# A change to a kernel

A Trainium2 kernel in raw Bass. Each change is traced through the code before it is run; then its result is given, and at the end why.

## The inputs

From the reference program:

~~~python
kernel_name = 'mk_conv_attn_hybrid_d2_conv_nchw384_r4_ec6125'
~~~

The reference program's inputs, by name, type and shape:

~~~text
x: float32 [16, 96, 16, 16]
L0_conv_weight_coord: float32 [1, 4, 2]
L0_conv_radius: float32 [1, 4, 1, 1]
L0_conv_weights: float32 [1, 96, 4]
L1_attn_w_attn: float32 [96, 288]
L1_attn_w_proj: float32 [96, 96]
L1_ffn_W1: float32 [384, 96]
L1_ffn_b1: float32 [384]
L1_ffn_W2: float32 [96, 384]
L1_ffn_b2: float32 [96]
~~~

## The kernel

This version passes the check below. Parts that the changes do not touch are left out, as marked.

~~~python
from contextlib import ExitStack
import numpy as np
import concourse.bass as bass
from concourse import mybir
F32 = mybir.dt.float32
BF16 = mybir.dt.bfloat16
ALU = mybir.AluOpType
ACT = mybir.ActivationFunctionType
AX = mybir.AxisListType
ds = bass.ds
P = 128
B, C, SIDE = 16, 96, 16
T = SIDE * SIDE
NT = T // P
HEADS = 6
HD = C // HEADS
KSIZE = 11
POINTS = 4
PAIRS = B // 2
HID = 4 * C
HC = HID // P
QGROUPS = 5
GB = B // QGROUPS
GT = GB * T
HALF = GT // 2
# ... lines 26 to 31 left out
KROWS = len(SLOTS) * HD
GN_COLS = [slice(0, 4), slice(4, B)]
LN2_COLS = [slice(g * GB * NT, min(g + 2, QGROUPS) * GB * NT) for g in range(0, QGROUPS, 2)]
RING = 6
def shape_constants():
# ... lines 37 to 47 left out
    inv = (1.0 / np.float32(10000.0) ** (np.arange(0, HD, 2, dtype=np.float32) / np.float32(HD))).astype(np.float32)
    ang = np.repeat(np.arange(T, dtype=np.float32)[:, None] * inv[None], 2, axis=1)
    sign = np.where(np.arange(HD) % 2 == 0, -1.0, 1.0).astype(np.float32)
    lay = lambda t: np.tile(t.reshape(NT, P, 1, HD), (1, 1, 2 * HEADS, 1)).transpose(1, 0, 2, 3).reshape(P, -1)
# ... lines 52 to 57 left out
N_ROPE = NT * 2 * C
O_COS, O_SIN, O_SAME = N_GRID, N_GRID + N_ROPE, N_GRID + 2 * N_ROPE
N_CONST = O_SAME + C
def build(nc, x, weight_coord, radius, conv_w, w_attn, w_proj, w1, b1, w2, b2, const, out):
    x_v = x.rearrange("b c h w -> c b (h w)")
    out_v = out.rearrange("b c h w -> c b (h w)")
    with ExitStack() as ctx:
        def sb(name, shape, dt=F32):
            return ctx.enter_context(nc.sbuf_tensor(name, shape, dt))
        def sem(name):
            return ctx.enter_context(nc.semaphore(name))
        x_ring = sb("x_ring", [C, 2, 2, T])
        xn_ring = sb("xn_ring", [C, 2, 2, T])
        tok = sb("tok", [P, B, NT, C])
        xs_ring = sb("xs_ring", [P, 2, POINTS, NT, 2, C])
        toep = sb("toep", [P, POINTS, NT, SIDE, SIDE])
# ... lines 74 to 80 stand in the diff
        ident = sb("ident", [P, P])
        ident16 = sb("ident16", [P, P], BF16)
        mask = sb("mask", [P, P])
        mask16 = sb("mask16", [P, P], BF16)
        ones = sb("ones", [P, P])
        mhalf = sb("mhalf", [P, B * NT])
        gn_st = sb("gn_st", [C, B, 6])
        gn_mv = sb("gn_mv", [C, B, 2])
# ... lines 89 to 94 stand in the diff
        ln_rstd = sb("ln_rstd", [P, 2, 4])
        xl_ring = sb("xl_ring", [P, 2, 4, C])
# ... lines 97 to 105 stand in the diff
        v_all = sb("v_all", [P, B, NT, C])
        stack = sb("stack", [P, RING, HEADS, 2, T], BF16)
        x_all = stack[0:C, :, :, :, :].rearrange("p r h s n -> p (r h s n)").bitcast(F32)[:, 0:B * T]
# ... lines 109 to 114 stand in the diff
        rsum = sb("rsum", [P, NT * HEADS])
        o_norm = sb("o_norm", [P, NT, C])
        ot_ring = sb("ot_ring", [C, 2, T])
        ln2_st = sb("ln2_st", [P, B * NT, 6])
        ln2_mean = sb("ln2_mean", [P, B * NT])
        ln2_tmp = sb("ln2_tmp", [P, 3, B * NT])
# ... lines 121 to 151 left out
        bank = ctx.enter_context(nc.psum_tensor("bank", [P, 8, 512], F32))
        s_xall = [sem(f"s_xall{i}") for i in range(4)]
        s_small = sem("s_small")
        s_weights = sem("s_weights")
        s_xr = [sem(f"s_xr{i}") for i in range(2)]
        s_zero = sem("s_zero")
        s_ident = sem("s_ident")
        s_setup = sem("s_setup")
        s_id16 = sem("s_id16")
# ... lines 161 to 166 stand in the diff
        s_gvar = sem("s_gvar")
        s_grid = sem("s_grid")
        s_kones = sem("s_kones")
        s_cone = sem("s_cone")
        s_toep = sem("s_toep")
        s_gst = sem("s_gst")
# ... lines 173 to 175 left out
        s_grstd = sem("s_grstd")
# ... lines 177 to 184 left out
        s_xn = sem("s_xn")
        s_xnt = sem("s_xnt")
# ... lines 187 to 192 left out
        s_lnrstd = sem("s_lnrstd")
        s_xl = sem("s_xl")
        s_xlt = sem("s_xlt")
# ... lines 196 to 199 left out
        s_rcos = sem("s_rcos")
        s_rsin = sem("s_rsin")
        s_rope = sem("s_rope")
        s_qkt = sem("s_qkt")
# ... lines 204 to 262 left out
        def wait(eng, semaphore, count):
            if isinstance(count, int) and count <= 0:
                return
            eng.wait_ge(semaphore, count)
        def wait_apart(eng, semaphore, count):
            if not isinstance(count, int):
                eng.compute_val(count)
            eng.wait_ge(s_ident, 1)
            wait(eng, semaphore, count)
# ... lines 272 to 283 stand in the diff
            sp.dma_start(x_all[:, 0:4, :], x_v[:, 0:4, :]).then_inc(s_xall[0], 16)
            sp.dma_start(cst[:, 0:N_GRID], const[:, 0:N_GRID]).then_inc(s_small, 16)
            sp.dma_start(cst[:, O_SAME:N_CONST], const[:, O_SAME:N_CONST]).then_inc(s_same, 16)
            sp.dma_start(x_all[:, 8:12, :], x_v[:, 8:12, :]).then_inc(s_xall[2], 16)
            for k in range(2):
                sp.dma_start(x_ring[:, k, :, :], x_v[:, 2 * k:2 * k + 2, :]).then_inc(s_xr[k], 16)
            sp.dma_start(cst[:, O_COS:O_SAME], const[:, O_COS:O_SAME]).then_inc(s_ropet, 16)
            sp.dma_start(wa[:], w_attn).then_inc(s_weights, 16)
            sp.dma_start(wp[:], w_proj).then_inc(s_weights, 16)
            def load_x(i, n0):
                wait(sp, s_cv, n0 - 1 + 2 * i)
                b = 2 * n0 + 4 * i
                sp.dma_start(x_ring[:, n0 % 2, :, :], x_v[:, ds(b, 2), :]).then_inc(s_xr[n0 % 2], 16)
            with sp.Fori(0, PAIRS // 2 - 1) as i:
                for u in range(2):
                    load_x(i, 2 + u)
            sp.wait_ge(s_xn, PAIRS)
            def stack_image(i, n0):
                b, slot = n0 + RING * i, n0 % RING
                for r, (kp, qp) in enumerate(SLOTS):
                    q_part = parts[0:C, ds((b * 6 + qp) * T, T)]
                    src = bass.AP(q_part.tensor, q_part.offset, [q_part.ap[0], [(3 + kp - qp) * T, 2], [1, T]])
                    dst = stack[r * HD:(r + 1) * HD, slot, :, :, :].rearrange("d h s n -> d (h s n)")
                    sp.dma_start(dst, src).then_inc(s_stack[slot], 16)
            def stack_ready(i, n0):
# ... lines 309 to 312 left out
                wait(sp, s_sk, HEADS * (b - RING + 2))
            def max_row(i, n0):
                b, slot = n0 + RING * i, n0 % RING
                wait(sp, s_mtc, b + 1)
                for t in range(NT):
                    sp.dma_start(stack[KROWS:KROWS + 1, slot, :, 0, t * P:(t + 1) * P],
                                 nmax_t[t * HEADS:(t + 1) * HEADS, n0 % 2, :]).then_inc(s_mrow[slot], 16)
# ... lines 320 to 327 left out
            run(sp, step_b, start=4, first=4, unroll=RING, laps=2, last=B)
# ... lines 329 to 341 left out
        def _(pool):
            nc.gpsimd.memset(ident[:], 0.0)
# ... lines 344 to 346 left out
            nc.gpsimd.affine_select(out=ident[:], in_=ident[:], compare_op=ALU.not_equal, fill=1.0, base=0,
                                    pattern=[[-1, P]], channel_multiplier=1).then_inc(s_ident, 1)
# ... lines 349 to 353 left out
            def gn_rstds(k):
                cols = GN_COLS[k]
                pool.wait_ge(s_gvar, k + 1)
                nc.gpsimd.tensor_tensor(gn_rstd[:, cols], gn_tmp[:, 2, cols], mhalf[0:C, cols],
                                        ALU.pow).then_inc(s_grstd, 1)
            gn_rstds(0)
            pool.wait_ge(s_grstd, 1)
            nc.gpsimd.memset(stack[KROWS:KROWS + 1, :, :, 1, :].rearrange("o r h n -> o (r h) n"), 1.0).then_inc(s_kones, 1)
# ... lines 362 to 382 stand in the diff
                nc.gpsimd.tensor_tensor(parts_v[:, ds(2 * b, 2), 2, :], rest_ring[:, u], parts_v[:, ds(2 * b, 2), 1, :],
                                        ALU.subtract).then_inc(s_p2, 1)
            def ln_rstds(i, n0):
                wait(pool, s_lnvar, n0 + 2 * i + 1)
                nc.gpsimd.tensor_tensor(ln_rstd[:, n0 % 2, :], ln_var[:, n0 % 2, :], mhalf[:, 0:4],
                                        ALU.pow).then_inc(s_lnrstd, 1)
            pool.wait_ge(s_ropet, 16)
            def step_a(i, n0):
# ... lines 391 to 401 stand in the diff
                for hp in range(3):
                    wait_apart(pool, s_exp, HEADS * (n0 + RING * i) + 2 * (hp + 1))
                    v = pt_ring[:, n0 % 2, 2 * hp:2 * hp + 2, 0:2 * P]
# ... lines 405 to 416 stand in the diff
            third(0, PAIRS - 1, 1)
            step_b(0, 1)
            run(pool, step_b, **BB)
            def second_rstd(k):
                cols = LN2_COLS[k]
                pool.wait_ge(s_l2var, k + 1)
                nc.gpsimd.tensor_tensor(ln2_rstd[:, cols], ln2_var[:, cols], mhalf[:, cols],
                                        ALU.pow).then_inc(s_l2rstd, 1)
            def second_norm(g):
                pool.wait_ge(s_l2rstd, g // 2 + 1)
                wait(pool, s_x2t, 2 * (g - 1))
                cols = slice(GB * NT * g, GB * NT * (g + 1))
                t_g = tok[:, GB * g:GB * (g + 1), :, :].rearrange("p b t c -> p (b t) c")
                nc.gpsimd.tensor_tensor(x2_ring[:, g % 2], t_g, ln2_mean[:, cols].unsqueeze(2).broadcast_to(
                    [P, GB * NT, C]), ALU.subtract).then_inc(s_x2m, 1)
                pool.wait_ge(s_x2m, g + 1)
                nc.gpsimd.tensor_tensor(x2_ring[:, g % 2], x2_ring[:, g % 2], ln2_rstd[:, cols].unsqueeze(
                    2).broadcast_to([P, GB * NT, C]), ALU.mult).then_inc(s_x2, 1)
# ... lines 435 to 438 left out
            for n in range(QGROUPS):
                if n + 1 < QGROUPS:
                    second_norm(n + 1)
                if n < 2:
                    second_rstd(n + 1)
        @block.scalar
# ... lines 445 to 451 stand in the diff
            act.dma_start(w1_in[:], w1.rearrange("(c p) k -> p c k", p=P)).then_inc(s_weights, 16)
# ... lines 453 to 462 stand in the diff
            nc.scalar.copy(w2_b[:].rearrange("p k c -> p (k c)"), bank[:, 7, 0:HC * C]).then_inc(s_wcopy, 1)
            def qkv_out(i, n0, u):
                b = 2 * (n0 + 2 * i) + u
                wait(act, s_qkv, b + 1)
                wait(act, s_rope, b - 1)
                nc.scalar.copy(qk_ring[:, u, :].rearrange("p (t c) -> p t c", t=NT),
                               bank[:, 5:7, 0:2 * C]).then_inc(s_qk, 1)
                nc.scalar.copy(v_all[:, ds(b, 1), :, :].rearrange("p o t c -> p (o t) c"),
                               bank[:, 5:7, 2 * C:3 * C]).then_inc(s_vc, 1)
            def first_parts(i, n0, u):
                b = 2 * (n0 + 2 * i) + u
# ... lines 474 to 479 stand in the diff
                wait(act, s_qkv, 2 * q - 2)
                nc.scalar.copy(lt_ring[:, n0 % 2, :], bank[0:C, 4, :]).then_inc(s_lt, 1)
            def step_a(i, n0):
# ... lines 483 to 489 stand in the diff
                nc.scalar.copy(tok[:, ds(2 * j, 2), :, :],
                               bank[:, 2 + n0 % 2, 0:NT * 2 * C].rearrange("p (t b c) -> p b t c", t=NT, b=2)
                               ).then_inc(s_tok, 1)
                if n0 >= 2:
# ... lines 494 to 500 stand in the diff
                prev = (n0 - 2) % RING
                wait(act, s_mrow[prev], 16 * NT * ((n0 - 2) // RING + i + 1))
                nc.scalar.copy(nmax_t[:, n0 % 2, :], bank[0:NT * HEADS, 2, 3 * P:4 * P]).then_inc(s_mtc, 1)
            def step_b(i, n0):
                b = n0 + RING * i
                s = n0 % 2
                def exps(hp):
                    for h in (2 * hp, 2 * hp + 1):
                        act.wait_ge(s_sk, HEADS * b + h + 1)
                        wait(act, s_pv, b - 1)
                        nc.scalar.activation(pt_ring[:, s, h, :], bank[:, 3 + h % 2, 0:T + P], ACT.Exp,
                                             scale=float(HD) ** -0.5).then_inc(s_exp, 1)
# ... lines 513 to 516 left out
                if n0 >= 2:
                    wait(act, s_ont, b - 1)
                    wait(act, s_proj, b - 2)
                    nc.scalar.copy(ot_ring[:, s, :], bank[0:C, 6, 0:T]).then_inc(s_ontc, 1)
                if n0 < B:
                    nc.scalar.copy(v_ring[:, s, :, :, 0:HD].rearrange("p t h d -> p (t h) d"),
                                   v_all[:, ds(b, 1), :, :].rearrange("p o t (h d) -> p (o t h) d", d=HD)
                                   ).then_inc(s_v, 1)
                if 1 <= n0 <= B:
                    wait(act, s_pv, b)
                    wait(act, s_otr, b - 2)
                    nc.scalar.copy(o_ring[:, 1 - s, :], bank[0:C, 7, :]).then_inc(s_o, 1)
                if n0 < B:
# ... lines 530 to 535 stand in the diff
            max_out(0, 0)
            first_parts(0, PAIRS - 2, 1)
            qkv_out(0, PAIRS - 1, 1)
            first_parts(0, PAIRS - 1, 0)
            act.wait_ge(s_wcen, 2)
            nc.scalar.activation(w1_b[:, 0:QGROUPS * W1_ROWS], w1_b[:, 0:QGROUPS * W1_ROWS], ACT.Sign)
            nc.scalar.activation(w2_b[:, :, 0:QGROUPS * W2_ROWS], w2_b[:, :, 0:QGROUPS * W2_ROWS],
# ... lines 543 to 547 left out
            run(act, step_b, **BB)
            def channel_major(g):
                for half in range(2):
                    act.wait_ge(s_x2t, 2 * g + half + 1)
                    wait(act, s_f1, 2 * HC * (g - 1))
                    nc.scalar.copy(x2t_ring[:, g % 2, half * HALF:(half + 1) * HALF],
                                   bank[0:C, 0, 0:HALF]).then_inc(s_x2c, 1)
            def hidden(g, r):
                act.wait_ge(s_f1, 2 * HC * g + r + 1)
                wait(act, s_h, 2 * (g - 1))
                nc.scalar.activation(y1_ring[:, g % 2, r * HALF:(r + 1) * HALF], bank[:, 1 + (2 * HC * g + r) % 3, 0:HALF],
                                     ACT.Identity, bias=b1_s[:, r % HC:r % HC + 1]).then_inc(s_y1, 1)
            def gelu(g, half):
# ... lines 561 to 564 left out
                for k in range(pieces):
                    cols = slice(half * HC * HALF + k * size, half * HC * HALF + (k + 1) * size)
                    nc.scalar.activation(h_ring[:, g % 2, cols], y1_ring[:, g % 2, cols], ACT.Gelu,
                                         scale=lim1[:, g % 2, 0:1]).then_inc(s_h, 1)
            def output(g):
                for half in range(2):
                    act.wait_ge(s_f2, 2 * g + half + 1)
                    wait(act, s_out, g - 1)
                    nc.scalar.activation(y2_ring[:, g % 2, half * HALF:(half + 1) * HALF],
                                         bank[0:C, 4 + half, 0:HALF], ACT.Identity, bias=b2_s[:, 0:1]).then_inc(s_y2, 1)
# ... lines 575 to 596 left out
            nc.scalar.copy(last_out, bank[0:C, 0, 0:T]).then_inc(s_last, 1)
            output(QGROUPS - 1)
        @block.vector
        def _(dve):
# ... lines 601 to 603 left out
            for k, cols in enumerate((slice(0, SIDE), slice(SIDE, N_GRID))):
                n = cols.stop - cols.start
                last = nc.vector.tensor_tensor(
                    grid_t[:, :, cols], cst[:, cols].unsqueeze(1).broadcast_to([P, POINTS, n]),
                    at[:, :, k].unsqueeze(2).broadcast_to([P, POINTS, n]), ALU.subtract)
            last.then_inc(s_grid, 1)
            dve.wait_ge(s_rinv, 1)
            nc.vector.tensor_scalar(nrinv[:, 1, :], nrinv[:, 0, :], -1.0, None, ALU.mult).then_inc(s_rinv, 1)
            dve.wait_ge(s_grid, 1)
            nc.vector.tensor_scalar(grid_n[:], grid_t[:], -1.0, None, ALU.mult).then_inc(s_grid, 1)
            def gn_channels(k):
                cols = GN_COLS[k]
                for b in range(cols.start, cols.stop):
                    if b % 4 == 0:
                        dve.wait_ge(s_xall[b // 4], 16)
                    nc.vector.bn_stats(gn_st[:, b, :], x_all[:, b, :]).then_inc(s_gst, 1)
                for b in range(cols.start, cols.stop):
# ... lines 621 to 623 left out
            def gn_means(k):
                cols = GN_COLS[k]
                dve.wait_ge(s_gps, 2 * k + 1)
                nc.vector.tensor_scalar(gn_mean[:, cols], bank[0:C, 4, cols], 1.0 / GN_GROUP, None,
                                        ALU.mult).then_inc(s_gnsteps, 1)
                dve.wait_ge(s_gnsteps, 3 * k + 1)
                nc.vector.tensor_tensor(gn_tmp[:, 0, cols], gn_mv[:, cols, 0], gn_mean[:, cols],
                                        ALU.subtract).then_inc(s_gnsteps, 1)
                dve.wait_ge(s_gnsteps, 3 * k + 2)
                nc.vector.tensor_tensor(gn_tmp[:, 1, cols], gn_tmp[:, 0, cols], gn_tmp[:, 0, cols],
                                        ALU.mult).then_inc(s_gnsteps, 1)
                dve.wait_ge(s_gnsteps, 3 * k + 3)
                nc.vector.tensor_tensor(gn_tmp[:, 0, cols], gn_tmp[:, 1, cols], gn_mv[:, cols, 1],
                                        ALU.add).then_inc(s_gsq, 1)
            def gn_vars(k):
                cols = GN_COLS[k]
                dve.wait_ge(s_gps, 2 * k + 2)
                nc.vector.tensor_scalar(gn_tmp[:, 2, cols], bank[0:C, 4, B + cols.start:B + cols.stop], 1.0 / GN_GROUP,
                                        GN_EPS, ALU.mult, ALU.add).then_inc(s_gvar, 1)
# ... lines 643 to 648 left out
            nc.vector.tensor_tensor(grid_t[:], grid_t[:], nrinv[:, 1, :].unsqueeze(2).broadcast_to(
                [P, POINTS, N_GRID]), ALU.mult).then_inc(s_grid, 1)
            gn_vars(0)
            dve.wait_ge(s_grid, 4)
            nc.vector.tensor_scalar(grid_t[:, :, SIDE:N_GRID], grid_t[:, :, SIDE:N_GRID], 1.0, None,
                                    ALU.add).then_inc(s_grid, 1)
            dve.wait_ge(s_grid, 5)
            def cone(p):
                gx = grid_t[:, p, 0:SIDE].unsqueeze(1).broadcast_to([P, NT * SIDE, SIDE])
# ... lines 658 to 689 stand in the diff
                dve.wait_ge(s_qk, b + 1)
                wait(dve, s_rope, b - 1)
                nc.vector.tensor_tensor(rc_ring[:, u, :], qk_ring[:, u, :], cst[:, O_COS:O_COS + N_ROPE],
                                        ALU.mult).then_inc(s_rcos, 1)
            def second_parts(i, n0, u):
                b = 2 * (n0 + 2 * i) + u
                dve.wait_ge(s_p0, b + 1)
                wait(dve, s_p2, b - 1)
                nc.vector.tensor_tensor(rest_ring[:, u], bank[0:C, 7, :].rearrange("c (s n) -> c s n", s=2),
                                        parts_v[:, ds(2 * b, 2), 0, :], ALU.subtract).then_inc(s_rest, 1)
                dve.wait_ge(s_rest, b + 1)
                nc.vector.tensor_copy(parts_v[:, ds(2 * b, 2), 1, :], rest_ring[:, u]).then_inc(s_p1, 1)
            def ln_stats(i, n0):
                q, s = n0 + 2 * i, n0 % 2
                wait_apart(dve, s_tok, q + 1)
                for t in range(4):
                    last = nc.vector.bn_stats(ln_st[:, s, t, :], tok[:, ds(2 * q + t // 2, 1), t % 2, :]
                                              .rearrange("p o c -> p (o c)"))
                last.then_inc(s_lnst, 1)
                wait_apart(dve, s_lnst, q + 1)
                for t in range(4):
                    last = nc.vector.bn_aggr(ln_mv[:, s, t, :], ln_st[:, s, t, :])
# ... lines 712 to 744 stand in the diff
            gn_vars(1)
# ... lines 746 to 752 stand in the diff
            nc.vector.tensor_reduce(w_sum[0:C, 0, :], w1_b[:, 0:QGROUPS * W1_ROWS].rearrange(
                "c (g r) -> c g r", g=QGROUPS), op=ALU.add, axis=AX.X).then_inc(s_wsum, 1)
            dve.wait_ge(s_wcopy, 2)
            nc.vector.tensor_reduce(w_sum[:, 1, :], w2_b[:, :, 0:QGROUPS * W2_ROWS].rearrange(
                "p k (g r) -> p g k r", g=QGROUPS), op=ALU.add, axis=AX.XY).then_inc(s_wsum, 1)
            run(dve, step_a, start=2, **A)
            def maxima(i, n0, h):
                b = n0 + RING * i
                dve.wait_ge(s_sq, HEADS * b + h + 1)
                if h == 0:
                    wait(dve, s_mt, b - 1)
                for t in range(NT):
                    first = t * P
                    last = nc.vector.tensor_reduce(nmax[:, n0 % 2, HEADS * t + h:HEADS * t + h + 1],
                                                   bank[:, h % 3, first:first + (t + 1) * P],
                                                   op=ALU.max, axis=AX.X, negate=True)
                last.then_inc(s_max, 1)
            def second_stats(k):
                cols = LN2_COLS[k]
                even, odd = ln2_st[:, cols, 1], ln2_st[:, cols, 4]
                dve.wait_ge(s_l2st, cols.stop // NT)
                nc.vector.tensor_tensor(ln2_mean[:, cols], even, odd, ALU.add)
                nc.vector.tensor_tensor(ln2_tmp[:, 0, cols], even, odd, ALU.subtract)
                nc.vector.tensor_tensor(ln2_tmp[:, 1, cols], ln2_st[:, cols, 2], ln2_st[:, cols, 5],
                                        ALU.add).then_inc(s_l2mv, 1)
                dve.wait_ge(s_l2mv, 2 * k + 1)
                nc.vector.tensor_scalar(ln2_mean[:, cols], ln2_mean[:, cols], 0.5, None, ALU.mult)
                nc.vector.tensor_scalar(ln2_tmp[:, 1, cols], ln2_tmp[:, 1, cols], 1.0 / C, LN_EPS, ALU.mult, ALU.add)
                nc.vector.scalar_tensor_tensor(ln2_tmp[:, 2, cols], ln2_tmp[:, 0, cols], 0.25, ln2_tmp[:, 0, cols],
                                               ALU.mult, ALU.mult).then_inc(s_l2mv, 1)
                dve.wait_ge(s_l2mv, 2 * k + 2)
                nc.vector.tensor_tensor(ln2_var[:, cols], ln2_tmp[:, 1, cols], ln2_tmp[:, 2, cols],
                                        ALU.add).then_inc(s_l2var, 1)
            def step_b(i, n0):
# ... lines 787 to 790 left out
                if n0 >= 2:
                    dve.wait_ge(s_proj, b - 1)
                    t_b = tok[:, ds(b - 2, 1), :, :].rearrange("p o t c -> p (o t) c")
                    nc.vector.tensor_tensor(t_b, bank[:, 6, T:T + NT * C].rearrange("p (t c) -> p t c", t=NT), t_b,
                                            ALU.add).then_inc(s_res, 1)
                if 1 <= n0 <= B:
                    dve.wait_ge(s_otr, b)
                    o = bank[:, 5, 0:4 * C].rearrange("p (n k) -> p n k", k=2 * HD)
                    nc.vector.reciprocal(rsum[:], o[:, :, HD]).then_inc(s_rsum, 1)
                if n0 + 2 < B:
                    for h in range(4, HEADS):
                        maxima(i, n0 + 2, h)
                if 1 <= n0 <= B:
                    dve.wait_ge(s_rsum, b)
                    wait(dve, s_ont, b - 1)
                    nc.vector.tensor_tensor(o_norm[:].rearrange("p t (h d) -> p (t h) d", d=HD), o[:, :, 0:HD],
                                            rsum[:].unsqueeze(2).broadcast_to([P, NT * HEADS, HD]),
                                            ALU.mult).then_inc(s_on, 1)
                if n0 >= 2:
                    wait_apart(dve, s_res, b - 1)
                    for t in range(NT):
                        last = nc.vector.bn_stats(
                            ln2_st[:, ds(2 * (b - 2) + t, 1), :].rearrange("p o k -> p (o k)"),
                            tok[:, ds(b - 2, 1), t, :].rearrange("p o c -> p (o c)"))
                    last.then_inc(s_l2st, 1)
            ln_stats(0, PAIRS - 1)
            cosines(0, PAIRS - 2, 0)
# ... lines 818 to 832 stand in the diff
            nc.vector.tensor_scalar(w_mean[0:C, 0, :], bank[0:C, 3, 0:QGROUPS], 1.0 / (W1_ROWS * C), None, ALU.mult)
            nc.vector.tensor_scalar(w_mean[:, 1, :], bank[:, 3, QGROUPS:2 * QGROUPS], 1.0 / (W2_ROWS * HID), None,
                                    ALU.mult).then_inc(s_wmean, 1)
            dve.wait_ge(s_wmean, 1)
            v1 = w1_b[:, 0:QGROUPS * W1_ROWS].rearrange("c (g r) -> c g r", g=QGROUPS)
            nc.vector.tensor_tensor(v1, v1, w_mean[0:C, 0, :].unsqueeze(2).broadcast_to([C, QGROUPS, W1_ROWS]),
                                    ALU.subtract).then_inc(s_wcen, 1)
            for k in range(HC):
                v2 = w2_b[:, k, 0:QGROUPS * W2_ROWS].rearrange("p (g r) -> p g r", g=QGROUPS)
                last = nc.vector.tensor_tensor(
                    v2, v2, w_mean[:, 1, :].unsqueeze(2).broadcast_to([P, QGROUPS, W2_ROWS]), ALU.subtract)
            last.then_inc(s_wcen, 1)
            nc.vector.memset(w1_b[:, QGROUPS * W1_ROWS:HID], 0.0)
# ... lines 846 to 851 stand in the diff
            run(dve, step_b, **BB)
            def bounds(rows, shared, gmax, lim, signal, count):
                nc.vector.tensor_scalar(gmax[:, 1:2], shared, Q_EPS, 1.0 / QB, ALU.add, ALU.mult).then_inc(signal[0], 1)
                dve.wait_ge(signal[0], count)
                nc.vector.reciprocal(lim[:, 0:1], gmax[:, 1:2])
                nc.vector.tensor_tensor(lim[:, 1:3], gmax[:, 1:2].broadcast_to([rows, 2]), clip_at[0:rows, :],
                                        ALU.mult).then_inc(signal[1], 1)
# ... lines 859 to 903 left out
            def scaled_output(g):
# ... lines 905 to 910 left out
                for half in range(2):
                    cols = slice(half * HALF, (half + 1) * HALF)
                    last = nc.vector.scalar_tensor_tensor(out_ring[:, g % 2, cols], y[:, cols], lim2[0:C, 0:1],
                                                          bank[0:C, 6 + half, 0:HALF], ALU.mult, ALU.add)
# ... lines 915 to 940 left out
        def _(pe):
            same = cst[0:C, O_SAME:O_SAME + C]
            pe.wait_ge(s_same, 16)
            def gn_mean_sums(k):
                cols = GN_COLS[k]
                pe.wait_ge(s_gmv, k + 1)
                nc.tensor.matmul(bank[0:C, 4, cols], same, gn_mv[:, cols, 0], start=True, stop=True).then_inc(s_gps, 1)
            def gn_var_sums(k):
                cols = GN_COLS[k]
                pe.wait_ge(s_gsq, k + 1)
                nc.tensor.matmul(bank[0:C, 4, B + cols.start:B + cols.stop], same, gn_tmp[:, 0, cols],
# ... lines 952 to 954 left out
            pe.wait_ge(s_ident, 1)
            def transpose_pair(i, n0):
                j, s = n0 + 2 * i, n0 % 2
                pe.wait_ge(s_xn, j + 1)
                wait(pe, s_xs, j - 1)
                for t in range(NT):
                    for u in range(2):
                        k = 2 * t + u
                        last = nc.tensor.transpose(bank[:, s, k * C:(k + 1) * C], xn_ring[:, s, u, t * P:(t + 1) * P],
                                                   ident[0:C, 0:C])
                last.then_inc(s_xnt, 1)
            def convolve(i, n0, t, k):
                s = n0 % 2
                dst = bank[:, 2 + s, t * 2 * C:(t + 1) * 2 * C]
                for p in range(POINTS):
# ... lines 970 to 972 left out
                if k == NT - 1:
                    for u in range(2):
                        last = nc.tensor.matmul(dst[:, u * C:(u + 1) * C], x_ring[:, s, u, t * P:(t + 1) * P],
                                                ident[0:C, 0:C], start=False, stop=(u == 1))
                    return last
            def transpose_qk(i, n0, u):
                b = 2 * (n0 + 2 * i) + u
                pe.wait_ge(s_rope, b + 1)
                wait(pe, s_rest, b)
                for side in range(2):
                    for t in range(NT):
                        last = nc.tensor.transpose(bank[0:C, 7, side * T + t * P:side * T + (t + 1) * P],
                                                   qr_ring[:, u, (2 * t + side) * C:(2 * t + side + 1) * C], ident[:])
                last.then_inc(s_qkt, 1)
            def project_qkv(i, n0, u):
# ... lines 988 to 992 left out
                for t in range(NT):
                    last = nc.tensor.matmul(bank[:, 5 + t, 0:3 * C],
                                            lt_ring[:, n0 % 2, (2 * u + t) * P:(2 * u + t + 1) * P], wa[:],
                                            start=True, stop=True)
                last.then_inc(s_qkv, 1)
            def transpose_ln(i, n0):
                pe.wait_ge(s_xl, n0 + 2 * i + 1)
                wait(pe, s_lt, n0 + 2 * i)
                for t in range(4):
                    last = nc.tensor.transpose(bank[0:C, 4, t * P:(t + 1) * P], xl_ring[:, n0 % 2, t, :], ident[:])
# ... lines 1003 to 1008 stand in the diff
            for k in range(HC):
# ... lines 1010 to 1015 stand in the diff
                pe.wait_ge(s_xr[n0 % 2], 16 * (n0 // 2 + i + 1))
                pe.wait_ge(s_xs, j + 1)
                wait(pe, s_tok, j - 1)
                convolve(i, n0, 0, 0)
                if n0 + 1 < PAIRS:
                    transpose_pair(i, n0 + 1)
                if n0 >= 2:
                    project_qkv(i, n0 - 2, 1)
                convolve(i, n0, 0, 1)
                convolve(i, n0, 1, 0)
                if n0 >= 2:
                    transpose_qk(i, n0 - 2, 0)
                if n0 >= 1:
                    transpose_ln(i, n0 - 1)
                convolve(i, n0, 1, 1).then_inc(s_cv, 1)
                if n0 >= 2:
                    transpose_qk(i, n0 - 2, 1)
                if n0 >= 1:
                    project_qkv(i, n0 - 1, 0)
# ... lines 1035 to 1043 left out
            run(pe, step_a, start=1, **A)
            def scores_q(i, n0, h):
# ... lines 1046 to 1048 left out
                wait(pe, s_max, HEADS * b + h - 2)
                if h == 2:
                    wait(pe, s_mtc, b)
                for t in range(NT):
                    first, size = t * P, (t + 1) * P
                    nc.tensor.matmul(bank[:, h % 3, first:first + size],
                                     stack[0:KROWS, slot, h, 0, t * P:(t + 1) * P],
                                     stack[0:KROWS, slot, h, 1, 0:size], start=True, stop=False)
                    last = nc.tensor.matmul(bank[:, h % 3, first + t * P:first + size], ident16[:], mask16[:],
                                            start=False, stop=True)
                last.then_inc(s_sq, 1)
            def scores_k(i, n0, hp):
# ... lines 1061 to 1063 left out
                for e in range(2):
                    h = 2 * hp + e
                    wait(pe, s_exp, HEADS * b + h - 1)
# ... lines 1067 to 1070 left out
            def transpose_max(i, n0):
                b = n0 + RING * i
                pe.wait_ge(s_max, HEADS * (b + 1))
                wait(pe, s_mtc, b)
                nc.tensor.transpose(bank[0:NT * HEADS, 2, 3 * P:4 * P], nmax[:, n0 % 2, :], ident[:]).then_inc(s_mt, 1)
            def weighted_values(i, n0):
# ... lines 1077 to 1080 left out
                for g in range(2):
                    for t in range(NT):
                        for e in range(3):
                            h = 3 * g + e
                            rows = slice(2 * HD * e, 2 * HD * (e + 1))
                            w = v_ring[:, s, t, h, :]
                            if t == 0:
                                nc.tensor.matmul(bank[rows, 7, g * T:(g + 1) * T], w, pt_ring[:, s, h, P:P + T],
                                                 start=True, stop=False)
                            else:
                                last = nc.tensor.matmul(bank[rows, 7, g * T + P:(g + 1) * T], w,
                                                        pt_ring[:, s, h, 0:P], start=False, stop=True)
                last.then_inc(s_pv, 1)
            def transpose_o(i, n0):
# ... lines 1095 to 1097 left out
                for t in range(NT):
                    for g in range(2):
                        k = 2 * t + g
                        last = nc.tensor.transpose(bank[:, 5, k * C:(k + 1) * C],
                                                   o_ring[:, s, g * T + t * P:g * T + (t + 1) * P], ident[0:C, 0:C])
                last.then_inc(s_otr, 1)
            def transpose_norm(i, n0):
# ... lines 1105 to 1107 left out
                for t in range(NT):
                    last = nc.tensor.transpose(bank[0:C, 6, t * P:(t + 1) * P], o_norm[:, t, :], ident[:])
# ... lines 1110 to 1142 left out
            for h in range(3, HEADS):
# ... lines 1144 to 1152 left out
            for h in range(3, HEADS):
# ... lines 1154 to 1167 left out
            run(pe, step_b, **BB)
            def transpose_x2(g, half):
                pe.wait_ge(s_x2, g + 1)
                wait(pe, s_x2c, 2 * g + half)
                for t in range(3):
                    last = nc.tensor.transpose(bank[0:C, 0, t * P:(t + 1) * P], x2_ring[:, g % 2, 3 * half + t, :],
                                               ident[:])
# ... lines 1175 to 1195 left out
            def residual(g):
                wait(pe, s_out, g)
                for half in range(2):
                    for t in range(3):
                        k = 3 * half + t
                        last = nc.tensor.transpose(bank[0:C, 6 + half, t * P:(t + 1) * P],
                                                   tok[:, GB * g + k // NT, k % NT, :], ident[:])
                last.then_inc(s_t2t, 1)
            def hidden_row(g):
                pe.wait_ge(s_gm1, g + 1)
                nc.tensor.transpose(bank[0:1, 7, HALF:HALF + P], gmax1[:, 0:1], ident[:]).then_inc(s_row1, 1)
# ... lines 1207 to 1210 left out
            def output_row(g):
                pe.wait_ge(s_gm2, g + 1)
                nc.tensor.transpose(bank[0:1, 6, HALF:HALF + C], gmax2[0:C, 0:1], ident[0:C, 0:C]).then_inc(s_row2, 1)
# ... lines 1214 to 1219 left out
            pe.wait_ge(s_max, HEADS * B)
# ... lines 1221 to 1223 left out
            pe.wait_ge(s_exp, HEADS * B)
# ... lines 1225 to 1250 left out
            for t in range(NT):
                last = nc.tensor.transpose(bank[0:C, 0, t * P:(t + 1) * P], tok[:, B - 1, t, :], ident[:])
# ... lines 1253 to 1278 left out
~~~

## The check

Each version is built for the chip and then run in the instruction-level simulator with its race detector on. The run must end, and the outputs must be finite and agree with the reference within bounds. A version can fail by a data race, a semaphore race, a deadlock, NaN or inf, wrong values, a read of memory that it has not written, or a refusal by the build. The simulator fills memory that was never written with NaN and refuses most reads of bytes that still belong to an earlier tile.

## Change 1, to the kernel above

~~~diff
--- before.py
+++ after.py
@@ -74,7 +74,7 @@
         cst = sb("cst", [P, N_CONST])
         wc_bc = sb("wc_bc", [P, POINTS * 2])
         rad_bc = sb("rad_bc", [P, POINTS])
-        cw_bc = sb("cw_bc", [P, C, POINTS])
+        cw_bc = sb("cw_bc", [P, POINTS, C])
         grid_t = sb("grid_t", [P, POINTS, N_GRID])
         grid_n = sb("grid_n", [P, POINTS, N_GRID])
         nrinv = sb("nrinv", [P, 2, POINTS])
@@ -89,6 +89,7 @@
         gn_tmp = sb("gn_tmp", [C, 3, B])
         gn_mean = sb("gn_mean", [C, B])
         gn_rstd = sb("gn_rstd", [C, B])
+        gn_shift = sb("gn_shift", [C, B])
         ln_st = sb("ln_st", [P, 2, 4, 6])
         ln_mv = sb("ln_mv", [P, 2, 4, 2])
         ln_var = sb("ln_var", [P, 2, 4])
@@ -97,9 +98,10 @@
         lt_ring = sb("lt_ring", [C, 2, 4 * P])
         wa = sb("wa", [C, 3 * C])
         wp = sb("wp", [C, C])
+        centre = sb("centre", [C, C])
         qk_ring = sb("qk_ring", [P, 2, N_ROPE])
         rc_ring = sb("rc_ring", [P, 2, N_ROPE])
-        rs_tmp = sb("rs_tmp", [P, N_ROPE])
+        rs_ring = sb("rs_ring", [P, 2, N_ROPE])
         qr_ring = sb("qr_ring", [P, 2, N_ROPE])
         rest_ring = sb("rest_ring", [C, 2, 2, T])
         parts = sb("parts", [P, B * 3 * 2 * T], BF16)
@@ -109,6 +111,7 @@
         x_all = x_all.rearrange("c (b n) -> c b n", b=B)
         v_ring = sb("v_ring", [P, 2, NT, HEADS, 2 * HD])
         pt_ring = sb("pt_ring", [P, 2, HEADS, T + P])
+        cw_in = pt_ring[:, 0, 0, 0:C * POINTS].rearrange("p (c k) -> p c k", k=POINTS)
         nmax = sb("nmax", [P, 2, NT * HEADS])
         nmax_t = sb("nmax_t", [NT * HEADS, 2, P], BF16)
         o_ring = sb("o_ring", [C, 2, 2 * T])
@@ -161,6 +164,11 @@
         s_vones = sem("s_vones")
         s_rinv = sem("s_rinv")
         s_cw = sem("s_cw")
+        s_cwt = sem("s_cwt")
+        s_centre = sem("s_centre")
+        s_wac = sem("s_wac")
+        s_wacopy = sem("s_wacopy")
+        s_gshift = sem("s_gshift")
         s_same = sem("s_same")
         s_ropet = sem("s_ropet")
         s_gsq = sem("s_gsq")
@@ -272,12 +280,13 @@
         def run(eng, step, first, unroll, laps, last, start=0):
             for n in range(start, first):
                 step(0, n)
-            with eng.Fori(0, laps) as i:
-                for u in range(unroll):
-                    step(i, first + u)
+            if laps:
+                with eng.Fori(0, laps) as i:
+                    for u in range(unroll):
+                        step(i, first + u)
             for n in range(first + unroll * laps, last):
                 step(0, n)
-        A = dict(first=3, unroll=2, laps=2, last=PAIRS)
+        A = dict(first=PAIRS, unroll=1, laps=0, last=PAIRS)
         BB = dict(start=2, first=2, unroll=RING, laps=2, last=B - 2)
         @block.sync
         def _(sp):
@@ -362,21 +371,14 @@
             pool.wait_ge(s_kones, 1)
             gn_rstds(1)
             nc.gpsimd.memset(v_ring[:], 1.0).then_inc(s_vones, 1)
-            def rope(i, n0, u):
+            def sines(i, n0, u):
                 b = 2 * (n0 + 2 * i) + u
                 wait(pool, s_qk, b + 1)
-                wait(pool, s_rope, b)
+                wait(pool, s_rope, b - 1)
                 swapped = qk_ring[:, u, :].rearrange("p (n t) -> p n t", t=2)[:, :, ::-1]
-                nc.gpsimd.tensor_tensor(rs_tmp[:].rearrange("p (n t) -> p n t", t=2), swapped,
+                nc.gpsimd.tensor_tensor(rs_ring[:, u, :].rearrange("p (n t) -> p n t", t=2), swapped,
                                         cst[:, O_SIN:O_SIN + N_ROPE].rearrange("p (n t) -> p n t", t=2),
                                         ALU.mult).then_inc(s_rsin, 1)
-                wait(pool, s_rsin, b + 1)
-                wait(pool, s_rcos, b + 1)
-                wait(pool, s_qkt, b - 1)
-                nc.gpsimd.tensor_tensor(qr_ring[:, u, :].rearrange("p (k d h) -> p k d h", h=HEADS, d=HD),
-                                        rc_ring[:, u, :].rearrange("p (k h d) -> p k d h", h=HEADS, d=HD),
-                                        rs_tmp[:].rearrange("p (k h d) -> p k d h", h=HEADS, d=HD),
-                                        ALU.add).then_inc(s_rope, 1)
             def third(i, n0, u):
                 b = 2 * (n0 + 2 * i) + u
                 wait(pool, s_p1, b + 1)
@@ -391,11 +393,11 @@
                 if n0 >= 1:
                     ln_rstds(i, n0 - 1)
                 if n0 >= 2:
-                    rope(i, n0 - 2, 0)
+                    sines(i, n0 - 2, 0)
                 if n0 >= 3:
                     third(i, n0 - 3, 1)
                 if n0 >= 2:
-                    rope(i, n0 - 2, 1)
+                    sines(i, n0 - 2, 1)
                     third(i, n0 - 2, 0)
             run(pool, step_a, **A)
             def step_b(i, n0):
@@ -405,12 +407,12 @@
                     nc.gpsimd.affine_select(out=v, in_=v, compare_op=ALU.is_ge, fill=0.0, base=0,
                                             pattern=[[0, 2], [0, 2], [1, P]], channel_multiplier=-1).then_inc(s_sel, 1)
             ln_rstds(0, PAIRS - 1)
-            rope(0, PAIRS - 2, 0)
+            sines(0, PAIRS - 2, 0)
             third(0, PAIRS - 3, 1)
-            rope(0, PAIRS - 2, 1)
-            rope(0, PAIRS - 1, 0)
+            sines(0, PAIRS - 2, 1)
+            sines(0, PAIRS - 1, 0)
             third(0, PAIRS - 2, 0)
-            rope(0, PAIRS - 1, 1)
+            sines(0, PAIRS - 1, 1)
             third(0, PAIRS - 2, 1)
             step_b(0, 0)
             third(0, PAIRS - 1, 0)
@@ -445,7 +447,7 @@
         def _(act):
             act.dma_start(wc_bc[:], weight_coord.rearrange("o p k -> o (p k)").broadcast_to([P, POINTS * 2])).then_inc(s_small, 16)
             act.dma_start(rad_bc[:], radius.rearrange("o p a b -> o (p a b)").broadcast_to([P, POINTS])).then_inc(s_small, 16)
-            act.dma_start(cw_bc[:].rearrange("p c k -> p (c k)"),
+            act.dma_start(cw_in.rearrange("p c k -> p (c k)"),
                           conv_w.rearrange("o c k -> o (c k)").broadcast_to([P, C * POINTS])).then_inc(s_cw, 16)
             act.dma_start(x_all[:, 4:8, :], x_v[:, 4:8, :]).then_inc(s_xall[1], 16)
             act.dma_start(x_all[:, 12:16, :], x_v[:, 12:16, :]).then_inc(s_xall[3], 16)
@@ -453,10 +455,28 @@
             act.dma_start(w2_in[:], w2).then_inc(s_weights, 16)
             act.dma_start(b1_s[:], b1.rearrange("(c p) -> p c", p=P), allow_slow_non_contiguous=True).then_inc(s_weights, 16)
             act.dma_start(b2_s[:], b2.rearrange("(c o) -> c o", o=1), allow_slow_non_contiguous=True).then_inc(s_weights, 16)
-            for p in range(POINTS):
+            def normalise(i, n0):
+                j, s = n0 + 2 * i, n0 % 2
+                wait(act, s_xnt, j - 1)
+                for u in range(2):
+                    b = 2 * j + u
+                    last = nc.scalar.activation(xn_ring[:, s, u, :],
+                                                x_all[:, ds(b, 1), :].rearrange("c o n -> c (o n)"), ACT.Identity,
+                                                bias=gn_shift[:, ds(b, 1)], scale=gn_rstd[:, ds(b, 1)])
+                last.then_inc(s_xn, 1)
+            def cone_relu(p):
                 act.wait_ge(s_cone, p + 1)
                 m = toep[:, p].rearrange("p t y x -> p (t y x)")
                 nc.scalar.activation(m, m, ACT.Relu).then_inc(s_toep, 1)
+            cone_relu(0)
+            cone_relu(1)
+            act.wait_ge(s_gshift, 1)
+            normalise(0, 0)
+            normalise(0, 1)
+            cone_relu(2)
+            cone_relu(3)
+            act.wait_ge(s_wac, 1)
+            nc.scalar.copy(wa[:], bank[0:C, 6, 0:3 * C]).then_inc(s_wacopy, 1)
             act.wait_ge(s_wtr, 1)
             nc.scalar.copy(w1_b[:], bank[0:C, 5, 0:HID]).then_inc(s_wcopy, 1)
             act.wait_ge(s_wtr, 2)
@@ -474,6 +494,15 @@
                 wait(act, s_qkt, b + 1)
                 nc.scalar.copy(parts_v[:, ds(2 * b, 2), 0, :],
                                bank[0:C, 7, :].rearrange("c (s n) -> c s n", s=2)).then_inc(s_p0, 1)
+            def ln_apply(i, n0):
+                q, s = n0 + 2 * i, n0 % 2
+                wait(act, s_lnrstd, q + 1)
+                wait(act, s_xlt, q - 1)
+                for t in range(4):
+                    last = nc.scalar.activation(
+                        xl_ring[:, s, t, :], tok[:, ds(2 * q + t // 2, 1), t % 2, :].rearrange("p o c -> p (o c)"),
+                        ACT.Copy, scale=ln_rstd[:, s, t:t + 1])
+                last.then_inc(s_xl, 1)
             def ln_out(i, n0):
                 q = n0 + 2 * i
                 wait(act, s_xlt, q + 1)
@@ -483,7 +512,12 @@
                 j = n0 + 2 * i
                 if n0 >= 2:
                     qkv_out(i, n0 - 2, 1)
+                if n0 >= 1:
+                    ln_apply(i, n0 - 1)
+                if n0 >= 2:
                     first_parts(i, n0 - 2, 0)
+                if n0 + 1 < PAIRS and n0 >= 1:
+                    normalise(i, n0 + 1)
                 if n0 >= 1:
                     ln_out(i, n0 - 1)
                 act.wait_ge(s_cv, j + 1)
@@ -494,7 +528,9 @@
                     first_parts(i, n0 - 2, 1)
                 if n0 >= 1:
                     qkv_out(i, n0 - 1, 0)
-            run(act, step_a, **A)
+            step_a(0, 0)
+            act.wait_ge(s_gshift, 2)
+            run(act, step_a, start=1, **A)
             def max_out(i, n0):
                 b = n0 + RING * i
                 wait(act, s_mt, b + 1)
@@ -530,6 +566,7 @@
                     exps(1)
                     exps(2)
             qkv_out(0, PAIRS - 2, 1)
+            ln_apply(0, PAIRS - 1)
             ln_out(0, PAIRS - 1)
             first_parts(0, PAIRS - 2, 0)
             qkv_out(0, PAIRS - 1, 0)
@@ -658,32 +695,30 @@
                 gy = grid_t[:, p, SIDE:N_GRID].unsqueeze(2).broadcast_to([P, NT * SIDE, SIDE])
                 nc.vector.tensor_tensor(toep[:, p].rearrange("p t y x -> p (t y) x"), gx, gy,
                                         ALU.add).then_inc(s_cone, 1)
-            def normalise(i, n0):
-                j = n0 + 2 * i
-                s = n0 % 2
-                wait(dve, s_xnt, j - 1)
-                for u in range(2):
-                    b = 2 * j + u
-                    last = nc.vector.tensor_scalar(xn_ring[:, s, u, :],
-                                                   x_all[:, ds(b, 1), :].rearrange("c o n -> c (o n)"),
-                                                   gn_mean[:, ds(b, 1)], gn_rstd[:, ds(b, 1)], ALU.subtract, ALU.mult)
-                last.then_inc(s_xn, 1)
+            def gn_shifts(k):
+                cols = GN_COLS[k]
+                dve.wait_ge(s_grstd, k + 1)
+                nc.vector.scalar_tensor_tensor(gn_shift[:, cols], gn_mean[:, cols], -1.0, gn_rstd[:, cols],
+                                               ALU.mult, ALU.mult).then_inc(s_gshift, 1)
             def weigh(i, n0):
                 j, s = n0 + 2 * i, n0 % 2
                 dve.wait_ge(s_xnt, j + 1)
                 wait(dve, s_cv, j - 1)
                 src = bank[:, s, 0:NT * 2 * C].rearrange("p (k c) -> p k c", c=C)
                 for p in range(POINTS):
-                    w = cw_bc[:, :, p].unsqueeze(1).broadcast_to([P, NT * 2, C])
+                    w = cw_bc[:, p, :].unsqueeze(1).broadcast_to([P, NT * 2, C])
                     last = nc.vector.tensor_tensor(xs_ring[:, s, p].rearrange("p t b c -> p (t b) c"), src, w, ALU.mult)
                 last.then_inc(s_xs, 1)
             cone(0)
             cone(1)
-            dve.wait_ge(s_grstd, 1)
-            normalise(0, 0)
+            gn_shifts(0)
             cone(2)
             cone(3)
             dve.wait_ge(s_cw, 16)
+            nc.vector.tensor_copy(cw_bc[:], cw_in.rearrange("p c k -> p k c")).then_inc(s_cwt, 1)
+            dve.wait_ge(s_ident, 1)
+            nc.vector.tensor_scalar(centre[:], ident[0:C, 0:C], -1.0 / C, None, ALU.add).then_inc(s_centre, 1)
+            dve.wait_ge(s_cwt, 1)
             weigh(0, 0)
             def cosines(i, n0, u):
                 b = 2 * (n0 + 2 * i) + u
@@ -712,33 +747,30 @@
                 last.then_inc(s_lnmv, 1)
                 dve.wait_ge(s_lnmv, q + 1)
                 nc.vector.tensor_scalar(ln_var[:, s, :], ln_mv[:, s, :, 1], LN_EPS, None, ALU.add).then_inc(s_lnvar, 1)
-            def ln_apply(i, n0):
-                q, s = n0 + 2 * i, n0 % 2
-                dve.wait_ge(s_lnrstd, q + 1)
-                wait(dve, s_xlt, q - 1)
-                for t in range(4):
-                    last = nc.vector.tensor_scalar(
-                        xl_ring[:, s, t, :], tok[:, ds(2 * q + t // 2, 1), t % 2, :].rearrange("p o c -> p (o c)"),
-                        ln_mv[:, s, t, 0:1], ln_rstd[:, s, t:t + 1], ALU.subtract, ALU.mult)
-                last.then_inc(s_xl, 1)
+            def rotate(i, n0, u):
+                b = 2 * (n0 + 2 * i) + u
+                dve.wait_ge(s_rsin, b + 1)
+                wait(dve, s_rcos, b + 1)
+                wait(dve, s_qkt, b - 1)
+                nc.vector.tensor_tensor(qr_ring[:, u, :].rearrange("p (k d h) -> p k d h", h=HEADS, d=HD),
+                                        rc_ring[:, u, :].rearrange("p (k h d) -> p k d h", h=HEADS, d=HD),
+                                        rs_ring[:, u, :].rearrange("p (k h d) -> p k d h", h=HEADS, d=HD),
+                                        ALU.add).then_inc(s_rope, 1)
             def step_a(i, n0):
-                if n0 + 1 < PAIRS:
-                    normalise(i, n0 + 1)
                 if n0 >= 1:
                     ln_stats(i, n0 - 1)
                 if n0 >= 2:
                     cosines(i, n0 - 2, 0)
                 if n0 >= 3:
                     second_parts(i, n0 - 3, 1)
-                if n0 >= 1:
-                    ln_apply(i, n0 - 1)
                 if n0 >= 2:
-                    cosines(i, n0 - 2, 1)
+                    rotate(i, n0 - 2, 0)
                 if n0 + 1 < PAIRS:
                     weigh(i, n0 + 1)
                 if n0 >= 2:
+                    cosines(i, n0 - 2, 1)
                     second_parts(i, n0 - 2, 0)
-            normalise(0, 1)
+                    rotate(i, n0 - 2, 1)
             gn_channels(1)
             weigh(0, 1)
             gn_means(1)
@@ -746,7 +778,7 @@
             dve.wait_ge(s_setup, 1)
             nc.vector.tensor_copy(mask16[:], mask[:])
             nc.vector.tensor_copy(ident16[:], ident[:]).then_inc(s_id16, 1)
-            dve.wait_ge(s_grstd, 2)
+            gn_shifts(1)
             dve.wait_ge(s_ropet, 16)
             step_a(0, 1)
             dve.wait_ge(s_wcopy, 1)
@@ -818,15 +850,17 @@
             second_parts(0, PAIRS - 3, 1)
             for h in range(2):
                 maxima(0, 0, h)
-            ln_apply(0, PAIRS - 1)
+            rotate(0, PAIRS - 2, 0)
             cosines(0, PAIRS - 2, 1)
             for h in range(2, HEADS):
                 maxima(0, 0, h)
+            rotate(0, PAIRS - 2, 1)
             second_parts(0, PAIRS - 2, 0)
             for h in range(3):
                 maxima(0, 1, h)
             cosines(0, PAIRS - 1, 0)
             second_parts(0, PAIRS - 2, 1)
+            rotate(0, PAIRS - 1, 0)
             for h in range(3, HEADS):
                 maxima(0, 1, h)
             dve.wait_ge(s_wps, 1)
@@ -846,6 +880,7 @@
             nc.vector.memset(w2_b[:, :, QGROUPS * W2_ROWS:C], 0.0).then_inc(s_wready, 1)
             cosines(0, PAIRS - 1, 1)
             second_parts(0, PAIRS - 1, 0)
+            rotate(0, PAIRS - 1, 1)
             step_b(0, 0)
             second_parts(0, PAIRS - 1, 1)
             step_b(0, 1)
@@ -1003,6 +1038,8 @@
                 last.then_inc(s_xlt, 1)
             transpose_pair(0, 0)
             pe.wait_ge(s_weights, 16 * 6)
+            pe.wait_ge(s_centre, 1)
+            nc.tensor.matmul(bank[0:C, 6, 0:3 * C], centre[:], wa[:], start=True, stop=True).then_inc(s_wac, 1)
             for k in range(HC):
                 last = nc.tensor.transpose(bank[0:C, 5, k * P:(k + 1) * P], w1_in[:, k, :], ident[:])
             last.then_inc(s_wtr, 1)
@@ -1010,6 +1047,7 @@
                 last = nc.tensor.transpose(bank[:, 7, k * C:(k + 1) * C], w2_in[:, k * P:(k + 1) * P], ident[0:C, 0:C])
             last.then_inc(s_wtr, 1)
             pe.wait_ge(s_toep, POINTS)
+            pe.wait_ge(s_wacopy, 1)
             pe.wait_ge(s_wcopy, 2)
             def step_a(i, n0):
                 j = n0 + 2 * i
~~~

### Trace

**Step 1. The hunks in order.**
- `cw_bc` becomes [P, POINTS, C].
- `gn_shift` [C, B], `centre` [C, C] and `rs_ring` [P, 2, N_ROPE] are added. `rs_tmp` goes.
- `cw_in` is a view of `pt_ring[:, 0, 0, :]`.
- Five semaphores are added: `s_cwt`, `s_centre`, `s_wac`, `s_wacopy`, `s_gshift`.
- `run` skips `Fori` when `laps` is 0. `A` now unrolls all pairs.
- Pool: `rope` shrinks to `sines`.
- ACT: the `cw_in` load; `normalise` moves here from DVE; cone relus are interleaved; the `wa` copy comes from bank 6; `ln_apply` moves here; the order of `step_a` changes.
- DVE: `gn_shifts`, the `cw_bc` transpose, `centre` and `rotate` are added; `normalise` and `ln_apply` are removed.
- PE: a matmul into bank 6 and a wait on `s_wacopy`.

**Step 2. `cw_in` and `cw_bc`.** C*POINTS = 384 and T+P = 384, so the view fills one head row exactly. The DMA signals `s_cw` 16. DVE waits for 16, copies with `.then_inc(s_cwt, 1)`, and waits `s_cwt` 1 before `weigh(0, 0)`. `weigh` reads `cw_bc[:, p, :]`, matching the new layout. The first exp into `pt_ring` waits on `s_sk`, far downstream of `weigh`. Whether other early buffers share `pt_ring` stands in left-out lines.

**Step 3. The centring algebra.** `centre` = ident - 1/C, which is symmetric, so `centre.T @ wa` removes each column's mean over C. `ln_apply` then only scales by rstd, and (x - mean) @ wa is recovered. ACT's `Copy` here takes a per-partition scale and no bias. The values agree.

**Step 4. Bank 6 and `wa`.** PE waits `s_weights` 96 and `s_centre` 1, then writes bank 6 columns 0:288 in one matmul (288 ≤ 512). ACT waits `s_wac` 1, overwrites `wa` and signals `s_wacopy`. PE waits `s_wacopy` 1 before `step_a`, so no later PE write to bank 6 or read of `wa` in `step_a` overtakes the copy. This closes.

**Step 5. `gn_shift`.** DVE waits `s_grstd` k+1 and writes -mean*rstd. `gn_mean` was already fenced by `s_gnsteps`. ACT waits `s_gshift` 1 before pairs 0 and 1 (images 0 to 3, which are `GN_COLS[0]`), and 2 before `step_a(0, 1)`. x*rstd + shift equals (x - mean)*rstd.

**Step 6. Startup order.** ACT runs relu 0 and 1, then `normalise` 0 and 1, giving `s_xn` = 2. Relu 2 and 3 need DVE's `cone(2)` and `cone(3)`, which follow `gn_shifts(0)`; that needs only Pool's rstd. PE's `transpose_pair(0, 0)` needs `s_xn` 1, then the `wa` matmul runs. No cycle appears here.

**Step 7. Does the moved `normalise` still run early enough?** PE `step_a`, n0 = j, prints this order: `convolve(i, n0, 0, 0)`, `transpose_pair(i, n0 + 1)`, `project_qkv(i, n0 - 2, 1)`, then `transpose_qk(i, n0 - 2, 0)`. `transpose_pair` starts with `pe.wait_ge(s_xn, j + 1)` on its own index, so inside step n0 it waits for `s_xn` n0+2, the signal of `normalise(n0 + 1)`.

ACT `step_a` now runs `qkv_out(i, n0 - 2, 1)`, `ln_apply(i, n0 - 1)`, `first_parts(i, n0 - 2, 0)`, and only then `normalise(i, n0 + 1)`.

**Step 8. First trips.**
- Step 0: PE's `transpose_pair(0, 1)` needs `s_xn` 2, already present. ACT's step 0 copies `tok` after `s_cv` 1.
- Step 1: PE's `transpose_pair(0, 2)` needs `s_xn` 3. ACT has no `qkv_out` or `first_parts` before it, only `ln_apply(0, 0)`, which needs `s_lnrstd` 1. That comes from Pool after DVE's `ln_stats(0, 0)` on `s_tok` 1, given in step 0. Then `normalise(0, 2)` gives `s_xn` 3. PE goes on: `transpose_ln(0, 0)`, then `project_qkv(0, 0, 0)`, giving `s_qkv` 1. ACT's `qkv_out(0, 0, 0)` closes its step.
- Step 2, PE: after the first `convolve`, `transpose_pair(0, 3)` waits `s_xn` ≥ 4. The printed signals so far total 3.
- Step 2, ACT: the first instruction group is `qkv_out(0, 0, 1)`, with b = 1 and `wait(act, s_qkv, b + 1)`, so `s_qkv` ≥ 2. It stands at 1. The second signal comes from `project_qkv(0, 0, 1)`, in PE's step 2 behind the blocked `transpose_pair(0, 3)`.

PE therefore waits for ACT's `normalise(0, 3)`, which stands behind ACT's wait for a PE instruction that stands behind PE's wait.

**Step 9. Can anything break the cycle?** `s_xn` is incremented only in `normalise`, and only ACT now calls it; DVE's `normalise(i, n0 + 1)` at the head of its `step_a` is deleted, as is its call `normalise(0, 1)`. ACT called pairs 0 and 1 in the prelude and pair 2 in step 1, with nothing ahead. `s_qkv` rises only at `last.then_inc(s_qkv, 1)` in `project_qkv`, once per call. The hidden waits at the head of `project_qkv` could only delay it.

Waits on a queue are taken in program order. The Trainium skill gives TensorE a reorder that pulls only LDWEIGHTS ahead and keeps matmuls in program order, so it cannot release a later `s_qkv` signal past the earlier wait. ScalarE is strict FIFO.

A second cycle would stand even without the first: `first_parts(0, 0, 0)` waits `s_qkt` ≥ 1 from `transpose_qk(0, 0, 0)`, also behind `transpose_pair(0, 3)` in PE's step 2 and also ahead of `normalise(0, 3)` on ACT.

**Step 10. Remaining places.** `sines` writes `rs_ring[:, u]` after `s_rope` b-1, so the slot's previous reader, image b-2, is done. `rotate` waits `s_rsin`, `s_rcos` and `s_qkt` b-1. `ln_apply` waits `s_xlt` q-1 for its `xl_ring` slot. These are sound. Growth in space is 1536 + 384 + 64 = 1984 bytes per partition; the total cannot be formed from the printed lines.

**Step 11. Weighing.** The arithmetic and the new fences hold. The order on ACT does not: at pair step 2, `qkv_out` and `first_parts` precede `normalise(0, 3)`, while PE needs `normalise(0, 3)` before it can issue what those two await. This depends on no timing. The forecast is that the kernel hangs in step 2, with PE on `s_xn` 4 and ACT on `s_qkv` 2, and the other engines stopping behind them.

Verdict before the run: it deadlocks (chance of passing: 3 in 100).

### Result

The version deadlocked.

~~~text
DeadlockException: Deadlock detected!
simulate(): machine quiescent with 20 timeline(s) still parked — deadlock:
  core 0 I-1706: parked on SemWait { wait: SyncWait { sync_type: semaphore, id: 142, ant_name: Some("s_xnt"), wait_mode: sem_ge_imm, wait_value: Some(4), wait_reg: None }, receive_overhead_ns: 11 }
  core 0 I-2942: parked on SemWait { wait: SyncWait { sync_type: semaphore, id: 141, ant_name: Some("s_xn"), wait_mode: sem_ge_imm, wait_value: Some(4), wait_reg: None }, receive_overhead_ns: 12 }
  core 0 I-4553: parked on SemWait { wait: SyncWait { sync_type: semaphore, id: 144, ant_name: Some("s_cv"), wait_mode: sem_ge_reg, wait_value: None, wait_reg: Some("SP_tmp_68") }, receive_overhead_ns: 0 }
  core 0 I-456: parked on SemWait { wait: SyncWait { sync_type: semaphore, id: 154, ant_name: Some("s_qk"), wait_mode: sem_ge_imm, wait_value: Some(2), wait_reg: None }, receive_overhead_ns: 35 }
  core 0 I-780: parked on SemWait { wait: SyncWait { sync_type: semaphore, id: 153, ant_name: Some("s_qkv"), wait_mode: sem_ge_imm, wait_value: Some(2), wait_reg: None }, receive_overhead_ns: 8 }
[cut]
~~~

## Trying a fix

Steps 8 and 9 found this fault: PE's I-2942 awaits `s_xn` 4 in `transpose_pair(0, 3)` and ACT's I-780 awaits `s_qkv` 2 in `qkv_out(0, 0, 1)`. `normalise` must head ACT's `step_a`, ahead of both waits on later PE work. The message is cut.

~~~diff
--- before.py
+++ after.py
@@ -511,4 +511,6 @@
             def step_a(i, n0):
                 j = n0 + 2 * i
+                if n0 + 1 < PAIRS and n0 >= 1:
+                    normalise(i, n0 + 1)
                 if n0 >= 2:
                     qkv_out(i, n0 - 2, 1)
@@ -517,6 +519,4 @@
                 if n0 >= 2:
                     first_parts(i, n0 - 2, 0)
-                if n0 + 1 < PAIRS and n0 >= 1:
-                    normalise(i, n0 + 1)
                 if n0 >= 1:
                     ln_out(i, n0 - 1)
~~~

At the head, `normalise(i, n0 + 1)` needs only `s_xnt` n0, signalled by `transpose_pair(i, n0 - 1)` in PE's step n0 - 2, so `s_xn` 4 arrives before PE's `project_qkv(0, 0, 1)`. Counts and space stay the same. The printed waits of steps 2 and 3 then close in order. The remaining risk is the tail, where `rotate` now stands between DVE's `maxima` calls and PE's order is left out. Chance of passing: 87 in 100.

The patched version passed the check.

The run confirms that moving `normalise` ahead of `qkv_out` ends the deadlock; the patched version was not run on a chip. It cures the fault by reordering and adds no wait; given up is `qkv_out` first in ACT's step. "must head" is too strong: `normalise(i, n0 + 2)` at the previous step's end would serve, with pair 2 kept behind the wait for `s_gshift` 2. At `n0` 1, the forecast's `transpose_pair(i, n0 - 1)` stands before PE's steps, not in "step n0 - 2".

## Why change 1 failed

In the passing kernel DVE issued `normalise(i, n0 + 1)` at the head of its step, so ACT's wait for `s_qkv` 2 did not stand ahead of `normalise(0, 3)`. The deciding rule is the code's: each stream passes its waits in order. The Trainium skill gives strict FIFO for ScalarE and program-order matmuls, so a chip would hang too (not run).

The trace in hindsight. Steps 7 and 8 and the rings of step 9 decided it and hold. Step 9's "with nothing ahead" is false: `ln_apply(0, 0)` and the wait for `s_gshift` 2 stand ahead of pair 2, and relus 0 and 1 and the wait for `s_gshift` 1 ahead of pairs 0 and 1; none of them needs a signal that PE issues only behind `transpose_pair(0, 3)`, so the verdict stands. Step 9's second ring, through `s_qkt`, is real in the code but lies behind the parked `s_qkv` wait, so no run shows it; the patched version removes it by the same move. Step 2 left the early sharing of `pt_ring` to left-out lines, and step 10 could not form the space total; the patched version's pass leaves both without a failure in the simulator.

To carry over. When a producer block moves to another engine's in-order stream, check every wait now issued ahead of it: if one needs a signal that the consumer issues only after waiting for that producer, the two streams deadlock. Issue the producer ahead of that wait, or have the consumer's stream issue the awaited signal before it waits for the producer; here the repair issues the producer at the head of the step.
